# A change to a kernel

A Trainium2 kernel in raw Bass. Each change is traced through the code before it is run; then its result is given, and at the end why.

## The inputs

From the reference program:

~~~python
kernel_name = 'mk_flamingo_gated_d1_seqx_r4_d6c0cb'
~~~

The reference program's inputs, by name, type and shape:

~~~text
x: float32 [8, 256, 256]
ctx_1024: float32 [8, 120, 256]
mask_Bx1xS2_bk0: bool [8, 1, 120]
g_xattn: float32 [1]
g_ffn: float32 [1]
L0_xattn_W_out: float32 [256, 256]
L0_xattn_scale: float32 []
L0_xattn_log_C: float32 []
L0_ffn_W_gate: float32 [256, 8]
L0_ffn_W_in: float32 [8, 256, 1024]
L0_ffn_b_in: float32 [8, 1024]
L0_ffn_W_out: float32 [8, 1024, 256]
L0_ffn_b_out: float32 [8, 256]
~~~

## The kernel

This version passes the check below. Parts that the changes do not touch are left out, as marked.

~~~python
import math
from contextlib import ExitStack
import concourse.bass as bass
from concourse import mybir
def flamingo_layer(nc, x, keys_dram, vals_dram, mask_cols, scalars, wo_t, w_gate, w_in, b_in,
                   w_out, b_out, out):
    f32 = mybir.dt.float32
    f32r = mybir.dt.float32r
    bf16 = mybir.dt.bfloat16
    i32 = mybir.dt.int32
    u32 = mybir.dt.uint32
    u8 = mybir.dt.uint8
# ... lines 13 to 15 left out
    P = 128
    B, S, D = x.shape
    NK = vals_dram.shape[1]
    H = 16
    DH = D // H
    DC = D // P
    ST = S // P
    NT = B * ST
    TOK = B * S
    E = w_gate.shape[1]
    F = w_in.shape[2]
    FC = F // P
    TOPK = 2
# ... lines 29 to 32 left out
    ROWS = 32
    RG = P // ROWS
    PH = ROWS // DH
    SUMS = DC * PH * ST
    CH = H // DC
    AT_START = 18
    SLOT = 256
    SS = SLOT // P
# ... lines 41 to 46 stand in the diff
    EARLY = 2
    CLOSED = B - 3
    LOADS = [(0, ST), (ST, 2 * ST), (2 * ST, NT // 2), (NT // 2, NT)]
    HP = FC // 2
    slots_dram = nc.dram_tensor("slot_rows", (E * CAP, PAY), f32, kind="Internal").ap()
    with ExitStack() as stack:
        first_half = stack.enter_context(ExitStack())
        def sb(name, shape, dt=f32, until=stack):
            return until.enter_context(nc.sbuf_tensor(name, shape, dt))
        def sem(name):
            return stack.enter_context(nc.semaphore(name))
        def pair_of(make):
            return [make(0), make(1)]
        x_all = sb("x_all", [P, NT, D])
# ... lines 61 to 67 left out
        xn = sb("xn", [P, ST, D])
        bn1 = sb("bn1", [P, ST, 6])
        mv1 = sb("mv1", [P, ST, 2])
        ve1 = sb("ve1", [P, ST])
        rstd1 = sb("rstd1", [P, ST])
        bn2 = sb("bn2", [P, ST, 6])
        mv2 = sb("mv2", [P, ST, 2])
# ... lines 75 to 81 stand in the diff
        gap = sb("gap", [P, ST])
        euler = sb("euler", [P, ST])
        egap = sb("egap", [P, ST])
        den = sb("den", [P, ST])
        onehot = sb("onehot", [P, TOPK, ST, E])
        member = sb("member", [P, ST, E], bf16)
        base = sb("base", [P, ST, E])
# ... lines 89 to 95 stand in the diff
        tok_id = sb("tok_id", [P, NT])
        e_iota = sb("e_iota", [P, TOPK * ST, E])
        first_row = sb("first_row", [P, E])
        t_iota = sb("t_iota", [P, E, NB])
        filled = sb("filled", [P, E])
        more = sb("more", [P, E, NB])
# ... lines 102 to 105 left out
        plan = sb("plan", [1, 4 * E], i32)
        TOTAL = 2 * E - 1
        w_in_raw = pair_of(lambda i: sb(f"w_in_raw{i}", [P, DC, F]))
        w_out_raw = pair_of(lambda i: sb(f"w_out_raw{i}", [P, FC, D]))
        w_in_sb = [sb("w_in_sb0", [P, 2, DC, F], f32r)]
        w_out_sb = [sb("w_out_sb0", [P, 2, FC, D], f32r)]
        b_in_sb = sb("b_in_sb", [P, E, FC])
        b_in_now = pair_of(lambda i: sb(f"b_in_now{i}", [P, FC]))
        warm = sb("warm", [P, 1])
        b_out_sb = sb("b_out_sb", [P, E, D])
        pad = sb("pad", [P, SS, PAY])
        tail = sb("tail", [P, SS, PAY - D])
        second = sb("second", [P, SS])
        wdiff = sb("wdiff", [P, SS])
        wgt = sb("wgt", [P, SS])
        dest_f = sb("dest_f", [P, SS])
        dest_i = sb("dest_i", [P, SS], i32)
        probs = sb("probs", [NK, 2, H, S], until=first_half)
        keys_raw = sb("keys_raw", [P, B, DC * PH, NK], until=first_half)
        keys = pair_of(lambda i: sb(f"keys{i}", [P, 2, DC * PH, NK], f32r, until=first_half))
# ... lines 126 to 128 left out
        q_t = pair_of(lambda i: sb(f"q_t{i}", [P, 2, DC, S], f32r, until=first_half))
# ... lines 130 to 132 left out
        wo_sb = sb("wo_sb", [P, DC, D], until=first_half)
        first_half.close()
        w_in_sb.append(sb("w_in_sb1", [P, 2, DC, F], f32r))
        w_out_sb.append(sb("w_out_sb1", [P, 2, FC, D], f32r))
        xs = sb("xs", [P, SS, PAY])
        xs_t = sb("xs_t", [P, 2, DC, SLOT], f32r)
        hid = sb("hid", [P, FC, SLOT])
        hid_parts = sb("hid_parts", [P, 2, FC, SLOT], f32r)
        y_sb = sb("y_sb", [P, SS, D])
        b_wgt = sb("b_wgt", [P, SS, D])
        bank = stack.enter_context(nc.psum_tensor("bank", [P, 8, 512], f32))
        SC = bank[:, 0:4, :]
        TQ = bank[:, 4, :]
        AT = bank[:, 5, :]
        AV = bank[:, 6, :]
        SV = bank[:, 7, 0:P]
# ... lines 149 to 155 stand in the diff
        XT = bank[:, 4, :]
        YB = [bank[:, 6 + s, :] for s in range(SS)]
        def sems(*names):
            return [sem(n) for n in names]
        x_in = [sem(f"x_in{c}") for c in range(len(LOADS))]
        scal_in, mask_in, wo_in, wg_in, bias_in = sems("scal_in", "mask_in", "wo_in", "wg_in", "bias_in")
        keys_in = [sem(f"keys_in{b}") for b in range(B)]
        vals_in = [sem(f"vals_in{b}") for b in range(B)]
# ... lines 164 to 172 left out
        proj_done, x2_done, bn2_done, mv2_done, ve2_done, rstd2_done, xn2_done = sems(
            "proj_done", "x2_done", "bn2_done", "mv2_done", "ve2_done", "rstd2_done", "xn2_done")
        t2_done, xn2_t_done, gate_done, topv_done, topi_done, gap_done, egap_done = sems(
            "t2_done", "xn2_t_done", "gate_done", "topv_done", "topi_done", "gap_done", "egap_done")
        idx_done, w_done = sems("idx_done", "w_done")
        onehot_done, member_done, rank_done, base_done, rank_read, pos_done, picked_done, den_done = sems(
            "onehot_done", "member_done", "rank_done", "base_done", "rank_read", "pos_done", "picked_done",
# ... lines 180 to 186 stand in the diff
            "w_in_high", "w_out_high", "w_split", "second_out", "gelu_high", "gelu_full", "hid_low", "xs_high")
        b_in_done, xs_in, xs_free, tx_done, xs_t_done, h_done, y_done, y_sb_done = sems(
            "b_in_done", "xs_in", "xs_free", "tx_done", "xs_t_done", "h_done", "y_done", "y_sb_done")
        meta_step, b_wgt_done, y_sent = sems("meta_step", "b_wgt_done", "y_sent")
        front_out, closed, next_high, next_low = sems("front_out", "closed", "next_high", "next_low")
        x_view = x.rearrange("b (s p) d -> p (b s) d", p=P)
        slots_view = slots_dram.rearrange("(e t s p) w -> e t p s w", e=E, s=SS, p=P)
        sums_view = out[0:TOK, :].rearrange("(t p) d -> p t d", p=P)
        w_in_view = w_in.rearrange("e (c p) f -> e p c f", p=P)
# ... lines 196 to 201 stand in the diff
            row = eng.value_load(plan[0:1, bass.ds(e + 2 * E, 1)], min_val=0, max_val=(E - 1) * CAP + SLOT + TOK)
            eng.dma_start(slots_dram[bass.ds(row, SLOT), :].rearrange("(s p) w -> p s w", p=P), pad[:, :, :]
                          ).then_inc(done, 16)
        block = stack.enter_context(nc.Block())
        @block.sync
        def _(sp):
            def load_x(c):
                t0, t1 = LOADS[c]
                sp.dma_start(x_all[:, t0:t1, :], x_view[:, t0:t1, :]).then_inc(x_in[c], 16)
            def load_keys(b):
                sp.dma_start(keys_raw[:, b, :, :], keys_dram[b]).then_inc(keys_in[b], 16)
            def load_vals(b):
                sp.dma_start(vals[:, b, :, :], vals_dram[b]).then_inc(vals_in[b], 16)
# ... lines 215 to 229 left out
            sp.wait_ge(pad_done, 2 + SS)
            for e in range(EARLY):
                sp.dma_start(slots_view[e, 0], pad[:, :, :]).then_inc(front_out, 16)
            for e in range(1, E):
                sp.dma_start(slots_view[e, 2], pad[:, :, :]).then_inc(second_out, 16)
            def base_rows(b):
                sp.wait_ge(x2_done, b + 1)
# ... lines 237 to 244 stand in the diff
            base_rows(B - 2)
            sp.wait_ge(xs_free, 2)
            sp.dma_start(xs[:, :, :], slots_view[1, 0]).then_inc(xs_in, 16)
            base_rows(B - 1)
            sp.wait_ge(w_split, 1)
            sp.dma_start(w_in_raw[0][:, :, :], w_in_view[2]).then_inc(w_in_in[0], 16)
# ... lines 251 to 258 stand in the diff
                with sp.Fori(0, count) as t:
                    sp.wait_ge(pad_out, e * 16 + 16)
                    sp.wait_ge(xs_free, first + t + 1)
                    sp.dma_start(xs[:, :, :], slots_view[e, t + 1]).then_inc(xs_in, 16)
                return first
            def next_weights(e, i, first):
                sp.wait_ge(w_split, first + 1)
                sp.dma_start(w_in_raw[i][:, :, :], w_in_view[e + 2]).then_inc(w_in_in[i], 16)
                sp.dma_start(w_out_raw[i][:, :, :], w_out_view[e + 2]).then_inc(w_out_in[i], 16)
            def slots_then(e, i, weights=True, more=True):
                first = load_slots(e)
                if more:
                    end_with_pad(sp, e + 1, pad_out)
# ... lines 272 to 275 left out
            end_with_pad(sp, 2, pad_out)
            sp.wait_ge(next_low, 2 * DC)
            sp.dma_start(w_in_raw[1][:, :, :], w_in_view[3]).then_inc(w_in_in[1], 16)
            sp.dma_start(w_out_raw[1][:, :, :], w_out_view[3]).then_inc(w_out_in[1], 16)
            with sp.Fori(1, NPAIR - 1) as i:
# ... lines 281 to 284 left out
            total = sp.value_load(plan[0:1, TOTAL:TOTAL + 1], min_val=E, max_val=MAXT)
            sp.wait_ge(xs_free, total + 1)
            sp.dma_start(xs[:, :, :], slots_view[0, 0]).then_inc(xs_in, 16)
            sp.wait_ge(base_out, 16 * B)
        @block.gpsimd
        def _(pool):
# ... lines 291 to 300 left out
            def rstd(b, mv, ve, done_in, ve_done, r, done_out):
                pool.wait_ge(done_in, b + 1)
                pool.tensor_scalar(ve[:, :], mv[:, :, 1], EPS, None, ALU.add).then_inc(ve_done, 1)
                pool.wait_ge(ve_done, b + 1)
                pool.tensor_tensor(r[:, :], ve[:, :], minus_half[:, :], ALU.pow).then_inc(done_out, 1)
# ... lines 306 to 313 stand in the diff
                pool.tensor_copy(pay[i][:, :, D + 2], idx[:, 0, :])
                pool.tensor_copy(pay[i][:, :, D + 3], tok_id[:, b * ST:(b + 1) * ST])
                pool.wait_ge(w_done, b + 1)
                pool.tensor_tensor(pay[i][:, :, D + 1], pay[i][:, :, D], egap[:, :], ALU.mult).then_inc(pay_done, 1)
                pool.wait_ge(pay_done, b + 1)
                pool.wait_ge(slots_done, b + 1)
                for k in range(TOPK):
# ... lines 321 to 330 stand in the diff
                if 0 <= b - 1 < B:
                    rstd(b - 1, mv2, ve2, mv2_done, ve2_done, rstd2, rstd2_done)
                if 0 <= b - 2:
                    send(b - 2, b + 3 if b + 3 < B else None)
                elif b + 3 < B:
                    rstd(b + 3, mv1, ve1, mv1_done, ve1_done, rstd1, rstd1_done)
            rstd(0, mv1, ve1, mv1_done, ve1_done, rstd1, rstd1_done)
            rstd(1, mv1, ve1, mv1_done, ve1_done, rstd1, rstd1_done)
# ... lines 339 to 346 left out
            rstd(2, mv1, ve1, mv1_done, ve1_done, rstd1, rstd1_done)
# ... lines 348 to 360 left out
            pool.iota(tok_id[:, :], [[P, NT]], channel_multiplier=1, **iota)
            pool.iota(e_iota[:, :, :], [[0, TOPK * ST], [1, E]], channel_multiplier=0, **iota)
            pool.iota(t_iota[:, :, :], [[0, E], [SLOT, NB]], channel_multiplier=0, **iota
                      ).then_inc(consts_done, 1)
            pool.memset(pad[:, :, 0:D + 2], 0.0).then_inc(pad_done, 1)
            pool.memset(pad[:, :, D + 2:D + 3], -1.0).then_inc(pad_done, 1)
            for s in range(SS):
                pool.iota(pad[:, s, D + 3:D + 4], [[0, 1]], base=TOK + s * P, channel_multiplier=1,
                          allow_small_or_imprecise_dtypes=True).then_inc(pad_done, 1)
            step(1)
            pool.wait_ge(pad_done, 2 + SS)
            pool.dma_start(out[TOK:TOK + SLOT, :].rearrange("(s p) d -> p s d", p=P), pad[:, :, 0:D]
                           ).then_inc(y_sent, 16)
# ... lines 374 to 381 stand in the diff
                    if later(t, EARLY):
                        after = value(pool, t * SS + (s + 2))
                        pool.wait_ge(plan_done, 1)
                        pool.wait_ge(y_sb_done, after)
                    else:
                        pool.wait_ge(y_sb_done, t * SS + (s + 2))
                    pool.indirect_dma_start(
                        out=out, out_offset=bass.IndirectOffsetOnAxis(ap=dest_i[:, s:s + 1], axis=0),
                        in_=y_sb[:, s, :], in_offset=None, compute_op=ALU.add).then_inc(y_sent, 16)
            def expert(e):
                first = pool.value_load(plan[0:1, bass.ds(e, 1)], min_val=0, max_val=MAXT)
                end = pool.value_load(plan[0:1, bass.ds(e + E, 1)], min_val=1, max_val=MAXT)
# ... lines 394 to 401 left out
        def _(act):
# ... lines 403 to 411 left out
            def queries(b):
# ... lines 413 to 415 left out
                act.activation(q_t[b % 2][:, 0, :, :], TQ.rearrange("p (c q) -> p c q", c=DC), ACT.Copy
                               ).then_inc(q_high, 1)
            def keep_values(b):
# ... lines 419 to 421 left out
                act.activation(att_t[:, :, :], AV.rearrange("p (c q) -> p c q", c=DC), ACT.Copy).then_inc(av_kept, 1)
# ... lines 423 to 436 left out
            def xn2_turned(b):
                act.wait_ge(t2_done, b + 1)
                if b >= 1:
                    act.wait_ge(gate_done, b)
                act.activation(xn2_t[:, :, :], TQ.rearrange("p (c q) -> p c q", c=DC), ACT.Copy
# ... lines 442 to 480 left out
            act.activation(w_out_sb[1][:, 0, :, :], w_out_raw[1][:, :, :], ACT.Copy).then_inc(next_high, 1)
            act.activation(warm[:, :], scal2[:, 0:1], ACT.Gelu)
            def gelus(i, t, pairs):
                for m in pairs:
                    act.wait_ge(h_done, t * HP + (m + 1))
                    for out, done in ((hid_parts[:, 0], gelu_high), (hid, gelu_full)):
                        for k in range(2):
                            ins = act.activation(out[:, 2 * m + k, :], HB[m][:, k * SLOT:(k + 1) * SLOT],
                                                 ACT.Gelu, bias=b_in_now[i][:, 2 * m + k:2 * m + k + 1])
                        ins.then_inc(done, 1)
# ... lines 491 to 494 left out
            gelus(1, 1, range(HP))
            def expert(e, i):
                first = act.value_load(plan[0:1, bass.ds(e, 1)], min_val=0, max_val=MAXT)
                end = act.value_load(plan[0:1, bass.ds(e + E, 1)], min_val=1, max_val=MAXT)
                act.wait_ge(b_in_done, e + 1)
                with act.Fori(first, end) as t:
                    gelus(i, t, range(HP))
# ... lines 502 to 506 left out
        def _(dve):
            def rows(b, s):
                return x_all[:, b * ST + s, :]
            def stats(b, bn, mv, bnd, mvd):
                for s in range(ST):
                    ins = dve.bn_stats(bn[:, s, :], rows(b, s))
                ins.then_inc(bnd, 1)
                dve.wait_ge(bnd, b + 1)
                for s in range(ST):
                    ins = dve.bn_aggr(mv[:, s, :], bn[:, s, :])
                ins.then_inc(mvd, 1)
            def stats1(b):
                stats(b, bn1, mv1, bn1_done, mv1_done)
            def norm1(b):
                dve.wait_ge(rstd1_done, b + 1)
                if b >= 1:
                    dve.wait_ge(tq_done, b)
                for s in range(ST):
                    ins = dve.tensor_scalar(xn[:, s, :], rows(b, s), mv1[:, s, 0:1], rstd1[:, s:s + 1],
                                            ALU.subtract, ALU.mult)
                ins.then_inc(xn_done, 1)
            def split_keys(b):
                if b >= 2:
                    dve.wait_ge(sc_done, (b - 1) * DC)
                dve.wait_ge(keys_in[b], 16)
                dve.tensor_copy(keys[b % 2][:, 0, :, :], keys_raw[:, b, :, :]).then_inc(khi_done, 1)
                dve.wait_ge(khi_done, b + 1)
                dve.tensor_tensor(keys[b % 2][:, 1, :, :], keys_raw[:, b, :, :], keys[b % 2][:, 0, :, :], ALU.subtract
                                  ).then_inc(klo_done, 1)
            def low_query(b):
                dve.wait_ge(q_high, b + 1)
                dve.tensor_tensor(q_t[b % 2][:, 1, :, :], TQ.rearrange("p (c q) -> p c q", c=DC), q_t[b % 2][:, 0, :, :],
                                  ALU.subtract).then_inc(q_low, 1)
# ... lines 540 to 544 left out
            def attend(b):
                dve.wait_ge(av_kept, b + 1)
                dve.wait_ge(rb_done, b + 1)
                dve.tensor_tensor(att_t[:, :, :], att_t[:, :, :], RB.rearrange("p (c q) -> p c q", c=DC), ALU.mult
                                  ).then_inc(att_done, 1)
            def residual(b):
                dve.wait_ge(proj_done, b + 1)
                both = x_all[:, b * ST:(b + 1) * ST, :]
                dve.scalar_tensor_tensor(both, AT.rearrange("p (s d) -> p s d", s=ST), scal2[:, 2:3], both,
                                         ALU.mult, ALU.add).then_inc(x2_done, 1)
# ... lines 555 to 565 stand in the diff
                dve.wait_ge(gate_done, b + 1)
                after = b + 1
                gt = gate_bank(b)
                for s in range(ST):
                    ins = dve.max(top_v[:, s, :], gt[:, s, :])
                ins.then_inc(topv_done, 1)
                dve.wait_ge(topv_done, after)
                for s in range(ST):
                    ins = dve.max_index(top_i[:, s, :], top_v[:, s, :], gt[:, s, :])
                ins.then_inc(topi_done, 1)
# ... lines 576 to 581 left out
                dve.tensor_copy(idx[:, :, :].rearrange("p k s -> p s k"), top_i[:, :, 0:TOPK]).then_inc(idx_done, 1)
                dve.wait_ge(idx_done, after)
                dve.tensor_tensor(onehot[:, :, :, :].rearrange("p k s e -> p (k s) e"),
                                  idx[:, :, :].rearrange("p k s -> p (k s)").unsqueeze(2).to_broadcast([P, TOPK * ST, E]),
                                  e_iota[:, :, :], ALU.is_equal).then_inc(onehot_done, 1)
                dve.wait_ge(onehot_done, after)
# ... lines 588 to 594 stand in the diff
                dve.wait_ge(rank_done, after)
                if b == CLOSED:
                    dve.wait_ge(closed, 1)
                rk = rank_bank(b)
                in_tile = rk[:, 0:ST * E].rearrange("p (s e) -> p s e", s=ST)
                of_tile = rk[:, ST * E:2 * ST * E].rearrange("p (s e) -> p s e", s=ST)
# ... lines 601 to 606 left out
                dve.tensor_tensor(base[:, 0, :], base[:, 1, :], of_tile[:, 1, :], ALU.add).then_inc(rank_read, 1)
                dve.tensor_tensor(picked[:, :, :, :].rearrange("p k s e -> p k (s e)"),
                                  onehot[:, :, :, :].rearrange("p k s e -> p k (s e)"),
                                  pos[:, :, :].rearrange("p s e -> p (s e)").unsqueeze(1).to_broadcast([P, TOPK, ST * E]),
                                  ALU.mult).then_inc(picked_done, 1)
                dve.wait_ge(picked_done, after)
                dve.tensor_reduce(slot_f[:, :, :].rearrange("p k s -> p (k s)"),
                                  picked[:, :, :, :].rearrange("p k s e -> p (k s) e"), axis=AX.X, op=ALU.add
                                  ).then_inc(slot_done, 1)
                dve.wait_ge(slot_done, after)
                dve.tensor_copy(slot_i[i][:, :, :], slot_f[:, :, :]).then_inc(slots_done, 1)
                if after == CLOSED:
                    dve.wait_ge(rank_read, after)
                    dve.tensor_tensor(base[:, 0, 0:EARLY], base[:, 0, 0:EARLY], first_row[:, 0:EARLY], ALU.max
                                      ).then_inc(closed, 1)
            def b_in_of(e, i):
                dve.tensor_copy(b_in_now[i][:, :], b_in_sb[:, bass.ds(e, 1), :].squeeze(1)).then_inc(b_in_done, 1)
            def first_weights(b):
# ... lines 625 to 627 left out
                if b == 4:
                    dve.wait_ge(w_out_in[0], 16)
                    dve.tensor_copy(w_out_sb[0][:, 0, :, :], w_out_raw[0][:, :, :]).then_inc(w_out_high, 1)
# ... lines 631 to 634 left out
                if b == 7:
# ... lines 636 to 639 left out
                    for c in range(2):
                        half = slice(c * HP, (c + 1) * HP)
                        ins = dve.tensor_tensor(w_out_sb[0][:, 1, half, :], w_out_raw[0][:, half, :],
                                                w_out_sb[0][:, 0, half, :], ALU.subtract)
                    ins.then_inc(w_split, 1)
            def half_of_w_in(i, c):
                return [w[:, bass.ds(c, 1), :].squeeze(1) for w in (w_in_raw[i], w_in_sb[i][:, 0, :, :], w_in_sb[i][:, 1, :, :])]
            def half_of_w_out(i, c):
                return [w[:, bass.ds(c * HP, HP), :] for w in (w_out_raw[i], w_out_sb[i][:, 0, :, :], w_out_sb[i][:, 1, :, :])]
# ... lines 649 to 652 left out
            def low_w_in(i, c, t):
                raw, high, low = half_of_w_in(i, c)
                dve.wait_ge(hid_low, t * HP + 1)
                dve.tensor_tensor(low, raw, high, ALU.subtract)
            def high_w_out(i, c, n, t):
                raw, high, _ = half_of_w_out(i, c)
                dve.wait_ge(w_out_in[i], n * 16 + 16)
                dve.tensor_copy(high, raw)
            def low_w_out(i, c, t):
                raw, high, low = half_of_w_out(i, c)
                dve.wait_ge(hid_low, t * HP + 2)
# ... lines 664 to 675 stand in the diff
            dve.wait_ge(shift_done, 1)
            dve.tensor_scalar(shift[:, :], shift[:, :], 0.0, None, ALU.min).then_inc(shift_done, 1)
            dve.wait_ge(shift_done, 2)
# ... lines 679 to 684 stand in the diff
            stats1(2)
            def step(b):
                if 0 <= b - 1 < B:
                    invert(b - 1)
                if b + 1 < B:
                    split_keys(b + 1)
                if 0 <= b - 1 < B:
                    attend(b - 1)
                if 0 <= b - 2:
                    choose(b - 2)
                if b + 2 < B:
                    norm1(b + 2)
                if b + 1 < B:
                    low_query(b + 1)
# ... lines 699 to 707 left out
                if b + 3 < B:
                    stats1(b + 3)
            step(0)
            dve.wait_ge(scal_done, 2)
            dve.wait_ge(x_in[3], 16)
# ... lines 713 to 717 left out
            def link(ins):
                count[0] += 1
                ins.then_inc(route_step, 1)
                dve.wait_ge(route_step, count[0])
            def make_plan():
                dve.wait_ge(rank_read, B)
                link(dve.tensor_tensor(filled[:, :], base[:, 0, :], first_row[:, :], ALU.subtract))
                link(dve.tensor_tensor(more[:, :, :], filled[:, :].unsqueeze(2).to_broadcast([P, E, NB]),
                                       t_iota[:, :, :], ALU.is_gt))
                link(dve.tensor_reduce(n_tiles[:, :], more[:, :, :], axis=AX.X, op=ALU.add))
                link(dve.tensor_tensor(n_tiles[:, :], n_tiles[:, :], least[:, :], ALU.max))
                link(dve.tensor_tensor_scan(n_scan[:, :], ones[:, 0:E], n_tiles[:, :], float(EARLY), ALU.mult, ALU.add))
                link(dve.tensor_tensor(start[:, :], n_scan[:, :], n_tiles[:, :], ALU.subtract))
                dve.tensor_copy(plan[0:1, 0:E], start[0:1, :])
# ... lines 732 to 741 stand in the diff
                if later(t, 1):
                    dve.wait_ge(meta_step, 5 * t)
                dve.tensor_copy(tail[:, :, :], xs[:, :, D:PAY]).then_inc(xs_free, 1)
            def meta(e, t):
                dve.wait_ge(xs_free, t + 2)
                dve.tensor_scalar(second[:, :], tail[:, :, 2], e_iota[:, 0, bass.ds(e, 1)], None, ALU.not_equal
# ... lines 748 to 754 left out
            def low(m, t):
                dve.wait_ge(gelu_full, t * HP + (m + 1))
                dve.tensor_tensor(hid_parts[:, 1, 2 * m:2 * m + 2, :], hid[:, 2 * m:2 * m + 2, :],
                                  hid_parts[:, 0, 2 * m:2 * m + 2, :], ALU.subtract).then_inc(hid_low, 1)
            def rows_out(e, t, splits=False):
                dve.wait_ge(meta_step, 5 * t + 5)
                for s in range(SS):
                    ins = dve.tensor_scalar(b_wgt[:, s, :], b_out_sb[:, bass.ds(e, 1), :].squeeze(1),
                                            wgt[:, s:s + 1], None, ALU.mult)
                ins.then_inc(b_wgt_done, 1)
                dve.wait_ge(y_sent, t * (16 * SS) + 16)
                ins = dve.tensor_copy(dest_i[:, :], dest_f[:, :])
                if not splits:
                    ins.then_inc(w_split, 1)
                dve.wait_ge(b_wgt_done, t + 1)
                for s in range(SS):
                    dve.wait_ge(y_done, t * SS + (s + 1))
                    dve.scalar_tensor_tensor(y_sb[:, s, :], YB[s][:, 0:D], wgt[:, s:s + 1], b_wgt[:, s, :],
                                             ALU.mult, ALU.add).then_inc(y_sb_done, 1)
# ... lines 774 to 776 left out
                dve.tensor_tensor(w_in_sb[1][:, 1, c, :], w_in_raw[1][:, c, :], w_in_sb[1][:, 0, c, :], ALU.subtract
                                  ).then_inc(next_low, 1)
            def low_next_w_out(c):
                if c == 0:
                    dve.wait_ge(next_high, 2)
                half = slice(c * HP, (c + 1) * HP)
# ... lines 783 to 790 stand in the diff
            choose(last - 1)
            norm2(last)
            slots(last - 1)
# ... lines 794 to 804 stand in the diff
                low_next_w_out(c)
            rows_out(0, 0)
            meta(1, 1)
            for m in range(HP):
                low(m, 1)
            turned(2)
            keep_tail(2)
            rows_out(1, 1)
            def expert(e, i, n, more=True):
                first = dve.value_load(plan[0:1, bass.ds(e, 1)], min_val=0, max_val=MAXT)
                end = dve.value_load(plan[0:1, bass.ds(e + E, 1)], min_val=1, max_val=MAXT)
# ... lines 816 to 818 left out
                with dve.Fori(first, end) as t:
# ... lines 820 to 822 left out
                    low(0, t)
# ... lines 824 to 826 left out
                    low(1, t)
                    turned(t + 1)
                    low(2, t)
                    if more:
                        low_w_out(1 - i, half, t)
                    low(3, t)
# ... lines 833 to 841 left out
            dve.wait_ge(y_sent, total * (16 * SS) + 16)
            dve.memset(wgt[:, :], 0.0)
        @block.tensor
        def _(pe):
            def turn(dst, src):
                for s in range(ST):
                    for c in range(DC):
                        ins = pe.transpose(dst[:, c * S + s * P:c * S + (s + 1) * P], src[:, s, c * P:(c + 1) * P],
                                           ident[:, :])
                return ins
            def turn_queries(b):
# ... lines 853 to 857 left out
                turn(TQ, xn).then_inc(tq_done, 1)
            def scores(b, c):
                if c == 0:
                    pe.wait_ge(klo_done, b + 1)
                    pe.wait_ge(q_low, b + 1)
                if b * DC + c >= 1:
                    pe.wait_ge(tanh_done, b * DC + c)
                k, q = keys[b % 2], q_t[b % 2]
                for p in range(PH):
                    for k_part, q_part in PARTS:
                        for r in range(RG):
                            rows = slice(r * ROWS, (r + 1) * ROWS)
                            ins = pe.matmul(SC[0:NK, r, p * S:(p + 1) * S],
                                            k[rows, k_part, c * PH + p, :], q[rows, q_part, c, :],
                                            start=((k_part, q_part) == PARTS[0]), stop=((k_part, q_part) == PARTS[-1]))
                ins.then_inc(sc_done, 1)
            def values(b, c):
# ... lines 875 to 880 left out
                for p in range(PH):
                    for s in range(ST):
                        for r in range(RG):
                            h = (c * RG + r) * PH + p
                            v = (c * PH + p) * ST + s
                            ins = pe.matmul(SV[r * ROWS:(r + 1) * ROWS, :], ones_pad[:, v, :],
                                            probs[:, b % 2, h, s * P:(s + 1) * P], start=(v == 0), stop=(v == SUMS - 1))
                if c == DC - 1:
                    ins.then_inc(sums_done, 1)
                if c == 0 and b >= 1:
                    pe.wait_ge(av_kept, b)
                for p in range(PH):
                    for r in range(RG):
                        h = (c * RG + r) * PH + p
                        ins = pe.matmul(AV[r * ROWS:(r + 1) * ROWS, c * S:(c + 1) * S], vals[:, b, h, :],
                                        probs[:, b % 2, h, :], start=(p == 0), stop=(p == PH - 1))
                ins.then_inc(av_done, 1)
            def spread(b):
# ... lines 899 to 901 left out
                for c in range(DC):
                    for s in range(ST):
                        ins = pe.matmul(RB[:, c * S + s * P:c * S + (s + 1) * P], sel[:, c, s, :], inv_sum[:, :],
                                        start=True, stop=True)
                ins.then_inc(rb_done, 1)
            def project(b):
                pe.wait_ge(att_done, b + 1)
                if b == B - 1:
                    pe.wait_ge(rank_read, LATE)
                elif b >= 1:
                    pe.wait_ge(topi_done, b)
                for s in range(ST):
                    for c in range(DC):
                        ins = pe.matmul(AT[:, s * D:(s + 1) * D], att_t[:, c, s * P:(s + 1) * P], wo_sb[:, c, :],
                                        start=(c == 0), stop=(c == DC - 1))
                ins.then_inc(proj_done, 1)
            def turn_xn2(b):
                pe.wait_ge(xn2_done, b + 1)
# ... lines 920 to 933 stand in the diff
                    for c in range(DC):
                        ins = pe.matmul(gt[:, s, :], xn2_t[:, c, s * P:(s + 1) * P], wg_sb[:, c, :],
                                        start=(c == 0), stop=(c == DC - 1))
                ins.then_inc(gate_done, 1)
            def rank(b):
                pe.wait_ge(member_done, b + 1)
                if b < LATE:
# ... lines 941 to 945 left out
            def step(b):
                if b < B:
                    scores(b, 1)
                if 0 <= b - 1 < B:
                    spread(b - 1)
                if 0 <= b - 2:
                    gate(b - 2)
                if b + 1 < B:
                    turn_queries(b + 1)
                if 0 <= b - 1 < B:
# ... lines 956 to 965 stand in the diff
                    turn_xn2(b - 1)
            def keep_busy(n):
                for _ in range(n):
                    pe.matmul(AT[:, 0:P], ident[:, :], ident[:, :], start=True, stop=True)
            pe.wait_ge(ident_done, 1)
            keep_busy(AT_START)
            turn_queries(0)
            scores(0, 0)
# ... lines 974 to 980 left out
            def turn_slots(t):
                pe.wait_ge(xs_in, (t + 1) * 16)
                turn(XT if later(t, 1) else HB[HP - 1], xs).then_inc(tx_done, 1)
            def first_product(i, t, ms):
                for m in ms:
                    for c in range(DC):
                        for w_part, x_part in PARTS:
                            ins = pe.matmul(HB[m // 2][:, (m % 2) * SLOT:(m % 2 + 1) * SLOT],
                                            w_in_sb[i][:, w_part, c, m * P:(m + 1) * P], xs_t[:, x_part, c, :],
                                            start=(c == 0 and (w_part, x_part) == PARTS[0]),
# ... lines 991 to 1013 stand in the diff
            gate(last - 2)
            project(last - 1)
            values(last, 0)
            rank(last - 2)
            values(last, 1)
            pe.wait_ge(tanh_done, B * DC)
            turn_slots(0)
            spread(last)
            turn_xn2(last - 1)
            project(last)
            gate(last - 1)
# ... lines 1025 to 1027 left out
            rank(last - 1)
            first_product(0, 0, (3,))
            turn_xn2(last)
            first_product(0, 0, (4,))
            gate(last)
            first_product(0, 0, (5, 6))
            rank(last)
# ... lines 1035 to 1050 stand in the diff
                pe.wait_ge(plan_done, 1)
                with pe.Fori(first, end) as t:
                    if e >= 2:
                        pe.wait_ge(w_split, first + 1)
# ... lines 1055 to 1062 stand in the diff
            for e in range(E):
                first = expert(e, first)
_OUT = (8, 256, 256)
_PAD_ROWS = 256
def kernel(**inputs):
    import numpy as np
# ... lines 1069 to 1074 left out
    rows, ph = 32, 32 // dh
    rg, dc = p // rows, d // p
# ... lines 1077 to 1084 left out
    laid_out = {
        "x": a["x"],
        "keys_dram": keys.reshape(b, p, dc * ph, nk),
        "vals_dram": vals.reshape(b, nk, h, rows),
# ... lines 1089 to 1100 left out
    rows = _OUT[0] * _OUT[1]
    out = nc.dram_tensor("out", (rows + _PAD_ROWS, _OUT[2]), mybir.dt.float32, kind="ExternalOutput").ap()
    flamingo_layer(nc, out=out, **aps)
    r = run_bass_kernel_spmd(nc, [laid_out], core_ids=[0])
    return r.results[0]["out"][:rows].reshape(_OUT)
~~~

## The check

Each version is built for the chip and then run in the instruction-level simulator with its race detector on. The run must end, and the outputs must be finite and agree with the reference within bounds. A version can fail by a data race, a semaphore race, a deadlock, NaN or inf, wrong values, a read of memory that it has not written, or a refusal by the build. The simulator fills memory that was never written with NaN and refuses most reads of bytes that still belong to an earlier tile.

## Change 1, to the kernel above

~~~diff
--- before.py
+++ after.py
@@ -41,6 +41,7 @@
     LEAST = 2
     MAXT = TOPK * TOK // SLOT + LEAST * E
     PAY = D + 4
+    PAYS = 3
     NB = TOK // SLOT
     NPAIR = E // 2
     CAP = TOK + 2 * SLOT
@@ -75,7 +76,7 @@
         ve2 = sb("ve2", [P, ST])
         rstd2 = sb("rstd2", [P, ST])
         minus_half = sb("minus_half", [P, ST])
-        pay = pair_of(lambda i: sb(f"pay{i}", [P, ST, PAY]))
+        pay = [sb(f"pay{i}", [P, ST, PAY]) for i in range(PAYS)]
         top_v = sb("top_v", [P, ST, 8])
         top_i = sb("top_i", [P, ST, 8], u32)
         idx = sb("idx", [P, TOPK, ST])
@@ -89,7 +90,7 @@
         pos = sb("pos", [P, ST, E])
         picked = sb("picked", [P, TOPK, ST, E])
         slot_f = sb("slot_f", [P, TOPK, ST])
-        slot_i = pair_of(lambda i: sb(f"slot_i{i}", [P, TOPK, ST], i32))
+        slot_i = [sb(f"slot_i{i}", [P, TOPK, ST], i32) for i in range(PAYS)]
         ones = sb("ones", [P, P])
         tri = sb("tri", [P, P], bf16)
         all_ones = sb("all_ones", [P, P], bf16)
@@ -149,7 +150,7 @@
         RB = bank[:, 7, :]
         LATE = B - 2
         def rank_bank(b):
-            return AT if b < LATE else bank[:, 6 + b - LATE, :]
+            return AV if b == LATE else AT
         def gate_bank(b):
             return rank_bank(b)[:, 0:ST * E].rearrange("p (s e) -> p s e", s=ST)
         HB = [bank[:, i, :] for i in range(HP)]
@@ -180,7 +181,7 @@
             "den_done")
         slot_done, slots_done, route_step, plan_done, pad_out, base_out = sems(
             "slot_done", "slots_done", "route_step", "plan_done", "pad_out", "base_out")
-        sent = pair_of(lambda i: sem(f"sent{i}"))
+        sent = [sem(f"sent{i}") for i in range(PAYS)]
         w_in_in = pair_of(lambda i: sem(f"w_in_in{i}"))
         w_out_in = pair_of(lambda i: sem(f"w_out_in{i}"))
         w_in_high, w_out_high, w_split, second_out, gelu_high, gelu_full, hid_low, xs_high = sems(
@@ -196,6 +197,8 @@
         w_out_view = w_out.rearrange("e (c p) d -> e p c d", p=P)
         def value(eng, v):
             return eng.to_reg(v)
+        def sent_by(i, b):
+            return 16 * TOPK * ST * ((b + PAYS - 1 - i) // PAYS)
         def later(b, n):
             return type(b) is not int or b >= n
         def end_with_pad(eng, e, done):
@@ -237,8 +240,8 @@
                 sp.dma_start(sums_view[:, b * ST:(b + 1) * ST, :], x_all[:, b * ST:(b + 1) * ST, :]).then_inc(base_out, 16)
             for b in range(B - 2):
                 base_rows(b)
-            for i in range(2):
-                sp.wait_ge(sent[i], 16 * TOPK * ST * ((CLOSED + 1 - i) // 2))
+            for i in range(PAYS):
+                sp.wait_ge(sent[i], sent_by(i, CLOSED))
             sp.wait_ge(klo_done, B // 2)
             sp.wait_ge(xs_free, 1)
             sp.dma_start(xs[:, :, :], slots_view[0, 0]).then_inc(xs_in, 16)
@@ -251,8 +254,8 @@
             sp.dma_start(w_out_raw[0][:, :, :], w_out_view[2]).then_inc(w_out_in[0], 16)
             sp.wait_ge(plan_done, 1)
             end_with_pad(sp, 0, pad_out)
-            for i in range(2):
-                sp.wait_ge(sent[i], 16 * TOPK * NT // 2)
+            for i in range(PAYS):
+                sp.wait_ge(sent[i], sent_by(i, B))
             def load_slots(e):
                 first = sp.value_load(plan[0:1, bass.ds(e, 1)], min_val=0, max_val=MAXT)
                 count = sp.value_load(plan[0:1, bass.ds(e + 3 * E, 1)], min_val=1, max_val=NB)
@@ -306,8 +309,8 @@
             def choice(b):
                 pool.wait_ge(gap_done, b + 1)
                 pool.tensor_tensor(egap[:, :], euler[:, :], gap[:, :], ALU.pow).then_inc(egap_done, 1)
-            def send(b, between=None):
-                i = b % 2
+            def send(b, between=None, choose_next=False):
+                i = b % PAYS
                 pool.wait_ge(egap_done, b + 1)
                 pool.wait_ge(den_done, 2 * b + 2)
                 pool.tensor_scalar(pay[i][:, :, D], den[:, :], scal2[:, 3:4], None, ALU.mult).then_inc(w_done, 1)
@@ -321,10 +324,12 @@
                     for s in range(ST):
                         pool.indirect_dma_start(
                             out=slots_dram,
-                            out_offset=bass.IndirectOffsetOnAxis(ap=slot_i[b % 2][:, k, s:s + 1], axis=0),
-                            in_=pay[b % 2][:, s, :], in_offset=None).then_inc(sent[b % 2], 16)
+                            out_offset=bass.IndirectOffsetOnAxis(ap=slot_i[i][:, k, s:s + 1], axis=0),
+                            in_=pay[i][:, s, :], in_offset=None).then_inc(sent[i], 16)
                         if between is not None and k == 0 and s == 0:
                             rstd(between, mv1, ve1, mv1_done, ve1_done, rstd1, rstd1_done)
+                        if choose_next and k == 0 and s == ST - 1:
+                            choice(b + 1)
             def step(b):
                 if 0 <= b - 2:
                     choice(b - 2)
@@ -374,8 +379,12 @@
             pool.wait_ge(front_out, 16 * EARLY)
             step(2)
             pool.wait_ge(second_out, 16 * (E - 1))
-            for b in range(3, B + 2):
+            for b in range(3, B):
                 step(b)
+            rstd(B - 1, mv2, ve2, mv2_done, ve2_done, rstd2, rstd2_done)
+            choice(B - 2)
+            send(B - 2, choose_next=True)
+            send(B - 1)
             pool.wait_ge(base_out, 16 * B)
             def results(t):
                 for s in range(SS):
@@ -555,11 +564,11 @@
                 dve.wait_ge(x2_done, b + 1)
                 stats(b, bn2, mv2, bn2_done, mv2_done)
             def norm2(b):
-                if b >= 2:
-                    dve.wait_ge(sent[b % 2], (b // 2) * (16 * TOPK * ST))
+                if b >= PAYS:
+                    dve.wait_ge(sent[b % PAYS], sent_by(b % PAYS, b))
                 dve.wait_ge(rstd2_done, b + 1)
                 for s in range(ST):
-                    ins = dve.tensor_scalar(pay[b % 2][:, s, 0:D], rows(b, s), mv2[:, s, 0:1], rstd2[:, s:s + 1],
+                    ins = dve.tensor_scalar(pay[b % PAYS][:, s, 0:D], rows(b, s), mv2[:, s, 0:1], rstd2[:, s:s + 1],
                                             ALU.subtract, ALU.mult)
                 ins.then_inc(xn2_done, 1)
             def choose(b):
@@ -588,7 +597,7 @@
                 dve.tensor_tensor(member[:, :, :], onehot[:, 0, :, :], onehot[:, 1, :, :], ALU.add
                                   ).then_inc(member_done, 1)
             def slots(b):
-                i = b % 2
+                i = b % PAYS
                 dve.wait_ge(egap_done, b + 1)
                 dve.tensor_scalar(den[:, :], egap[:, :], 1.0, None, ALU.add).then_inc(den_done, 1)
                 after = b + 1
@@ -664,12 +673,6 @@
                 dve.tensor_tensor(low, raw, high, ALU.subtract).then_inc(w_split, 1)
             dve.wait_ge(x_in[0], 16)
             stats1(0)
-            norm1(0)
-            split_keys(0)
-            low_query(0)
-            dve.wait_ge(x_in[1], 16)
-            stats1(1)
-            norm1(1)
             dve.wait_ge(c_done, 1)
             dve.tensor_scalar(shift[:, :], scal2[:, 1:2], -1.0, EXP_ROOM, ALU.mult, ALU.add
                               ).then_inc(shift_done, 1)
@@ -679,6 +682,12 @@
             dve.wait_ge(mask_in, 16)
             dve.tensor_scalar(key_bias[:, :], mask_u8[:, :], MASKED, shift[0:NK, :], ALU.mult, ALU.add
                               ).then_inc(shift_done, 1)
+            norm1(0)
+            split_keys(0)
+            low_query(0)
+            dve.wait_ge(x_in[1], 16)
+            stats1(1)
+            norm1(1)
             dve.memset(tail[:, :, :], 0.0).then_inc(xs_free, 1)
             dve.memset(wgt[:, :], 0.0).then_inc(y_sb_done, 1)
             dve.wait_ge(x_in[2], 16)
@@ -732,10 +741,12 @@
                 dve.tensor_copy(plan[0:1, E:2 * E], n_scan[0:1, :])
                 dve.tensor_copy(plan[0:1, 2 * E:3 * E], base[0:1, 0, :])
                 dve.tensor_copy(plan[0:1, 3 * E:4 * E], n_tiles[0:1, :]).then_inc(plan_done, 1)
-            def turned(t):
+            def turned(t, between=None):
                 dve.wait_ge(tx_done, t + 1)
                 turned_x = (XT if later(t, 1) else HB[HP - 1]).rearrange("p (c q) -> p c q", c=DC)
                 dve.tensor_copy(xs_t[:, 0, :, :], turned_x).then_inc(xs_high, 1)
+                if between is not None:
+                    attend(between)
                 dve.wait_ge(xs_high, t + 1)
                 dve.tensor_tensor(xs_t[:, 1, :, :], turned_x, xs_t[:, 0, :, :], ALU.subtract).then_inc(xs_t_done, 1)
             def keep_tail(t):
@@ -783,8 +794,7 @@
                 dve.tensor_tensor(w_out_sb[1][:, 1, half, :], w_out_raw[1][:, half, :], w_out_sb[1][:, 0, half, :],
                                   ALU.subtract).then_inc(next_low, 1)
             last = B - 1
-            turned(0)
-            attend(last)
+            turned(0, between=last)
             keep_tail(0)
             low_next_w_in(0)
             residual(last)
@@ -794,11 +804,12 @@
             low(0, 0)
             meta(0, 0)
             choose(last)
+            low(1, 0)
             slots(last)
+            low(2, 0)
             turned(1)
+            low(3, 0)
             keep_tail(1)
-            for m in range(1, HP):
-                low(m, 0)
             low_next_w_in(1)
             make_plan()
             for c in range(2):
@@ -920,14 +931,14 @@
                 pe.wait_ge(q_low, min(b + 3, B))
                 if b >= 1:
                     pe.wait_ge(xn2_t_done, b)
-                turn(TQ, pay[b % 2]).then_inc(t2_done, 1)
+                turn(TQ, pay[b % PAYS]).then_inc(t2_done, 1)
             def gate(b):
                 pe.wait_ge(xn2_t_done, b + 1)
                 if b == LATE:
                     pe.wait_ge(av_kept, B)
-                if b < LATE:
+                else:
                     pe.wait_ge(x2_done, b + 1)
-                    if b >= 1:
+                    if 1 <= b < LATE:
                         pe.wait_ge(rank_read, b)
                 gt = gate_bank(b)
                 for s in range(ST):
@@ -956,10 +967,10 @@
                     project(b - 1)
                 if b < B:
                     values(b, 0)
+                if b + 1 < B:
+                    scores(b + 1, 0)
                 if 0 <= b - 2:
                     rank(b - 2)
-                if b + 1 < B:
-                    scores(b + 1, 0)
                 if b < B:
                     values(b, 1)
                 if 0 <= b - 1 < B:
@@ -991,23 +1002,30 @@
                                             stop=(c == DC - 1 and (w_part, x_part) == PARTS[-1]))
                     if m % 2:
                         ins.then_inc(h_done, 1)
-            def second_product_high(i, t):
-                pe.wait_ge(y_sb_done, t * SS + 1)
+            def high_rows(i, t, s, ms):
+                if ms[0] == 0:
+                    pe.wait_ge(y_sb_done, t * SS + s if later(t, 1) else 1)
+                for m in ms:
+                    if m % 2 == 0 and s == 0:
+                        pe.wait_ge(gelu_high, t * HP + (m // 2 + 1))
+                    for w_part in range(2):
+                        pe.matmul(YB[s][:, 0:D], hid_parts[:, 0, m, s * P:(s + 1) * P],
+                                  w_out_sb[i][:, w_part, m, :], start=(m == 0 and w_part == 0), stop=False)
+            def low_rows(i, t, s):
                 for m in range(FC):
-                    if m % 2 == 0:
-                        pe.wait_ge(gelu_high, t * HP + (m // 2 + 1))
-                    for s in range(SS):
-                        for w_part in range(2):
-                            pe.matmul(YB[s][:, 0:D], hid_parts[:, 0, m, s * P:(s + 1) * P],
-                                      w_out_sb[i][:, w_part, m, :], start=(m == 0 and w_part == 0), stop=False)
-            def second_product_low(i, t):
-                for s in range(SS):
-                    for m in range(FC):
-                        if m % 2 == 0 and s == 0:
-                            pe.wait_ge(hid_low, t * HP + (m // 2 + 1))
-                        ins = pe.matmul(YB[s][:, 0:D], hid_parts[:, 1, m, s * P:(s + 1) * P],
-                                        w_out_sb[i][:, 0, m, :], start=False, stop=(m == FC - 1))
-                    ins.then_inc(y_done, 1)
+                    if m % 2 == 0 and s == 0:
+                        pe.wait_ge(hid_low, t * HP + (m // 2 + 1))
+                    ins = pe.matmul(YB[s][:, 0:D], hid_parts[:, 1, m, s * P:(s + 1) * P],
+                                    w_out_sb[i][:, 0, m, :], start=False, stop=(m == FC - 1))
+                ins.then_inc(y_done, 1)
+            def second_product(i, t, turn_next=None):
+                high_rows(i, t, 0, range(FC))
+                high_rows(i, t, 1, range(HP))
+                if turn_next is not None:
+                    turn_slots(turn_next)
+                low_rows(i, t, 0)
+                high_rows(i, t, 1, range(HP, FC))
+                low_rows(i, t, 1)
             last = B - 1
             scores(last, 1)
             spread(last - 1)
@@ -1035,16 +1053,13 @@
             first_product(0, 0, (7,))
             pe.wait_ge(xn2_t_done, B)
             turn_slots(1)
-            pe.wait_ge(rank_read, B)
-            second_product_high(0, 0)
-            second_product_low(0, 0)
+            pe.wait_ge(rank_read, LATE + 1)
+            second_product(0, 0)
             pe.wait_ge(xs_t_done, 2)
             pe.wait_ge(next_low, DC)
             first_product(1, 1, range(FC))
             pe.wait_ge(next_low, 2 * DC)
-            second_product_high(1, 1)
-            turn_slots(2)
-            second_product_low(1, 1)
+            second_product(1, 1, turn_next=2)
             def expert(e, first):
                 i = e % 2
                 end = pe.value_load(plan[0:1, E + e:E + e + 1], min_val=1, max_val=MAXT)
@@ -1055,8 +1070,7 @@
                     pe.wait_ge(xs_t_done, t + 1)
                     first_product(i, t, range(FC))
                     turn_slots(t + 1)
-                    second_product_high(i, t)
-                    second_product_low(i, t)
+                    second_product(i, t)
                 return end
             pe.wait_ge(plan_done, 1)
             first = EARLY
~~~

### Trace

1. The hunks in order, without judgement:
 - `PAYS = 3`. `pay`, `slot_i` and `sent` go from two to three.
 - `rank_bank(b)`: `AV` for b = LATE, otherwise `AT`. Bank 7 is no longer used for b = 7.
 - `sent_by` is added. SP's two groups of waits on `sent` use it.
 - Pool: `send` indexes modulo 3 and takes `choose_next`. The tail becomes rstd(7), choice(6), send(6), send(7).
 - DVE: `norm2` and `slots` index modulo 3. The shift/key_bias block moves ahead of `norm1(0)`. `turned` takes `between`, and the `low` calls spread around `slots(last)`.
 - PE: `turn_xn2` indexes modulo 3, and `gate` waits on x2_done for every b but 6. `rank(b-2)` moves behind `scores(b+1,0)`. The second product is reordered by output row tile, and rank_read is awaited at 7 instead of 8.

2. Counts of `sent`. With B = 8 and ST = 2, one `send` adds 16·2·2 = 64. `sent_by(i, 5)` gives (7//3, 6//3, 5//3) = 2, 2, 1 sends, which are b = 0,3; 1,4; 2. `sent_by(i, 8)` gives 3, 3, 2. Both agree with the batches in each residue. In `norm2(3)` the target is (5//3) = 1 send, batch 0. In `norm2(7)` it is (9//3) = 2 sends, batches 1 and 4. Can a later send fill a wait early? send(6) needs den_done for b = 6, which follows `norm2(6)` on DVE, and that waits for the full 128 on sent[0]. Sends on one semaphore are therefore separated by a wait for the full count. The Trainium skill's DMA page warns about two DMAs sharing a semaphore; here every target is the full sum of the sends it counts, and a later send on that semaphore comes behind `norm2`'s wait for that sum.

3. Reuse of `pay` and `slot_i`. `norm2(b)` overwrites pay[b%3] only after send(b-3) completed. PE's read of the old copy precedes gate(b-3), choice(b-3) and that send. In the tail `slots(7)` writes slot_i[1] after `norm2(7)` waited for batches 1 and 4. All names change together in norm2, slots, send and turn_xn2, so no index is left modulo 2.

4. Pool's tail. `rstd(7)` waits for mv2_done = 8. `residual(last)` ends in the second statistics, ahead of `choose(6)` on DVE, so it does not need choice(6). Inside send(6), `choice(7)` waits gap_done = 8 and overwrites `egap`. Readers of the old egap: Pool's multiply, closed by `pool.wait_ge(pay_done, b + 1)`, and DVE's den, closed by `pool.wait_ge(slots_done, b + 1)`. `den` is rewritten only after egap_done = 8, past Pool's use of it. Does gap_done = 8 need the two DMAs of send(6) not yet issued? It needs gate(7), xn2 of 7 and sent[1] ≥ 128, among others, and not those two DMAs. No cycle.

5. Bank of rank and gate 7. `project(7)` waits rank_read 6, so AT's ranks 0 to 5 have been read. gate(7) then writes AT; `pe.wait_ge(x2_done, b + 1)` with value 8 says residual(7) has read the projection. rank(7) follows member_done 8, after the max reads of the gate. gate(6) goes to AV behind av_kept 8. No later PE write uses bank 5.

6. Waiting for rank_read 7. YB[0] is bank 6, where rank 6 stood; rank_read 7 is its last read. YB[1] is bank 7, which held RB of the last batch; attend(7) read it, and `project(last)` waits att_done 8. DVE's read of rank 7 is in bank 5 and PE writes 6 and 7. The PSUM page of the Trainium skill makes different banks free of collision.

7. y_sb_done in `high_rows`. The memset gives 1. The read of YB[s] of tile t-1 raises the count to 1 + 2(t-1) + s + 1 = 2t + s, exactly `t * SS + s`. Tile 1: 2 and 3. For t = 0 the wait is 1, and step 6 covers the banks.

8. Accumulation groups. Row tile 0: high m 0..7, then low to stop at m = 7. Row tile 1: high 0..3, then (optionally turn_slots(2) into bank 4, and low of tile 0 in bank 6), high 4..7, low. `start` is true once per bank, at m = 0, w_part = 0, so no bits of the other group are cleared. The gelu_high waits are all taken with s = 0 before s = 1. y_done rises to 2t+1 and 2t+2, matching `rows_out`. DVE reads YB[0] while PE writes bank 7. The last y_done still comes behind every use of hid_parts and w_out_sb for that tile.

9. Does the new order on PE starve DVE? `low_rows(0)` needs all four hid_low. For tile 0, DVE does low(0), meta, choose(7), low(1), slots(7), low(2), turned(1), low(3). PE has issued first products 0..7, gate(7), rank(7) and turn_slots(1) before the second product; the rank_read 7 comes from slots(6), earlier. turned(1) needs xs_in 32, hence xs_free 2, from keep_tail(0). For expert tiles turn_slots(t+1) stands before the second product. For tile 1, turned(2) follows all low(m,1), while PE turns before `low_rows`. All progress. ACT's placement of its tile-0 gelus among xn2_turned is left out.

10. `turned(0, between=last)`: attend(7) now stands before xs_t_done 1. It needs rb_done 8 from `spread(last)`. PE issues that right after `turn_slots(0)`, before the first products that need xs_t. av_kept 8 depends on values(7,1), also earlier. invert(7) must already precede, since nothing stood between turned(0) and attend in the old order. turned(0) reads bank 3 and attend reads bank 7.

11. `rank(b-2)` behind `scores(b+1,0)`. With b = 4: scores(5,0) waits klo_done 6, q_low 6 and tanh_done 10. DVE's step(4) reaches low_query(5) through choose(2) and norm1(6), none of which waits for rank 2. norm1(6) needs rstd1 of 6, issued in Pool's send(1), which needs rank 1 from the preceding PE step. `slots` is in the part left out behind low_query, as the visible list has no place for it earlier. No cycle shows. The rank bank AT is not touched by scores.

12. DVE's moved start. norm1(0) now follows waits on `c_done`, `shift_done` and `mask_in`. Could c_done hang on norm1(0) or stats1(1)? The block reads scal2[:, 1:2] and mask_u8, neither derived from xn or statistics. The incrementer of c_done is left out. If it stood behind rstd(1) on Pool or behind queries(0) on ACT it would close a cycle; the printed lines do not show that. The data needed for c is only a loaded scalar, so an early position is natural. stats1(0) stays in front, so rstd(0) on Pool is still fed. xn, mv1 and rstd1 keep their relative order on DVE. This stays as residual risk.

13. Space: one more pay is 2·260·4 = 2080 bytes, slot_i is tiny, and one semaphore is added. Growth is small.

14. Weighing. No printed line gives a race, lost accumulation or wrong count. The riskiest new access is YB's early write at rank_read 7, closed by moving rank 7 to AT together with x2_done 8. The remaining doubt is a cycle through the unseen producer of c_done, or ACT's unseen order. The forecast is a pass.

Verdict before the run: it passes the check (chance of passing: 83 in 100).

### Result

The version passed the check.

## Why change 1 passed

A near version deadlocked:

~~~text
DeadlockException: Deadlock detected!
simulate(): machine quiescent with 64 timeline(s) still parked — deadlock:
  core 0 I-1091: parked on SemWait { wait: SyncWait { sync_type: semaphore, id: 205, ant_name: Some("h_done"), wait_mode: sem_ge_imm, wait_value: Some(5), wait_reg: None }, receive_overhead_ns: 8 }
  core 0 I-1849: parked on SemWait { wait: SyncWait { sync_type: semaphore, id: 206, ant_name: Some("y_done"), wait_mode: sem_ge_imm, wait_value: Some(1), wait_reg: None }, receive_overhead_ns: 7 }
[cut]
~~~

From that version to this one:

~~~diff
--- before.py
+++ after.py
@@ -1005,5 +1005,5 @@
             def high_rows(i, t, s, ms):
                 if ms[0] == 0:
-                    pe.wait_ge(y_sb_done, t * SS + (s + 1))
+                    pe.wait_ge(y_sb_done, t * SS + s if later(t, 1) else 1)
                 for m in ms:
                     if m % 2 == 0 and s == 0:
~~~

The fragile point is the reordered second product on PE. `second_product` calls `high_rows(i, t, 1, range(HP))` before `low_rows(i, t, 0)`, and only `low_rows` increments `y_done`. For tile 0, the memset of `wgt` makes `y_sb_done` 1. The next increment comes from `rows_out(0, 0)`, after `dve.wait_ge(y_done, t * SS + (s + 1))`, which asks for 1.

The near version waited for `t * SS + (s + 1)`, which is 2 at t = 0, s = 1. PE then needed DVE's first row output, and DVE needed the `y_done` that PE had not reached. The message shows a wait parked on `y_done` at 1, which fits DVE. It also shows one on `h_done` at 5, likely ACT's first gelu of tile 1, a consequence. The PE wait is not in the uncut part, so its place in the cycle comes from the code.

The passing line asks for 1 at t = 0 and for 2t + s afterwards: 2 and 3 at t = 1. Reading `YB[s]` of tile t-1 raises the count to 1 + 2(t-1) + (s+1) = 2t + s, so each wait covers exactly the last read of its own bank. At t = 0, `rank_read` 7 and `att_done` 8 free banks 6 and 7. The rule, that a wait may not require an increment lying behind the waiter's own later work, comes from the code.

On a chip. No chip run of this version is shown, and a pass in the simulator leaves that open.

The trace in hindsight. The forecast was right. Step 7 decided it: it derived 2t + s and the value 1 for tile 0, with step 6 covering the banks. Step 2 holds one false number: "In `norm2(7)` it is (9//3) = 2 sends". `sent_by(1, 7)` is (7 + 3 - 1 - 1)//3 = 8//3 = 2, while 9//3 is 3; the stated target of 2 sends stands. Step 12 left the incrementer of `c_done` open, step 9 ACT's order and step 10 the place of `invert(7)`; these rested on left-out lines. The pass settles in the simulator that neither of them closes a cycle. Step 9 looked for starvation through `hid_low` and did not name the `y_sb_done` and `y_done` cycle that a larger wait would make.

To carry over. When a product is split by output row and the second row's first part moves ahead of the first row's completion signal, check at tile 0 and at a later tile that its buffer-free wait equals the last read of that row's own bank, and does not need a result from the same tile.
